# A change to a kernel

A Trainium2 kernel in raw Bass. Each change is traced through the code before it is run; then its result is given, and at the end why.

## The inputs

From the reference program:

~~~python
kernel_name = 'mk_adj_resnorm_d2_adj_r2_8d173a'
~~~

The reference program's inputs, by name, type and shape:

~~~text
x: float32 [64, 128, 256]
adj: int32 [128, 128]
L0_gnn_W_heads: float32 [4, 256, 256]
L0_gnn_a_heads: float32 [4, 512]
L0_gnn_W_out: float32 [1024, 256]
L0_gnn_a_out: float32 [512]
L0_gnn_w1: float32 [256, 256]
L0_gnn_b1: float32 [256]
L0_gnn_w2: float32 [256, 256]
L0_gnn_b2: float32 [256]
L0_gnn_ln_gamma: float32 [256]
L0_gnn_ln_beta: float32 [256]
L1_gnn_Wq: float32 [256, 256]
L1_gnn_bq: float32 [256]
L1_gnn_Wk: float32 [256, 256]
L1_gnn_bk: float32 [256]
L1_gnn_Wv: float32 [256, 256]
L1_gnn_bv: float32 [256]
L1_gnn_Wo: float32 [256, 256]
L1_gnn_bo: float32 [256]
~~~

## The kernel

This version passes the check below. Parts that the changes do not touch are left out, as marked.

~~~python
from contextlib import ExitStack
import concourse.bass as bass
from concourse import mybir
F32 = mybir.dt.float32
F32R = mybir.dt.float32r
BF16 = mybir.dt.bfloat16
I32 = mybir.dt.int32
ALU = mybir.AluOpType
ACT = mybir.ActivationFunctionType
AX = mybir.AxisListType.X
P = 128
F = 256
KC = F // P
G = 2
HA = 4
O1 = HA * F
K1 = O1 // P
HM = 8
DH = F // HM
RT = P // DH
OB = HM // RT
MASKED = -1e11
SLOPE = 0.01
EPS = 1e-5
# ... lines 25 to 39 stand in the diff
class Count:
    def __init__(self, base, step=0, turn=None):
        self.base, self.step, self.turn = base, step, turn
    def plus(self, n):
        return Count(self.base + n, self.step, self.turn)
    def times(self, n):
        return Count(self.base * n, self.step * n, self.turn)
    def half(self):
        return Count(self.base // 2, self.step // 2, self.turn)
    def value(self):
        return self.base if self.turn is None else self.turn * self.step + self.base
def build(nc, x, xT, adj, W_heads, a_heads, W_out, a_out, w1, b1, w2, b2, ln_gamma, ln_beta,
          WqT, bq, WkT, bk, WvT, bv, WoT, bo, eye, pick, pick2, out):
    NB = x.shape[0]
    NG = NB // G
    FULL = LAGS["E"] + 2
# ... lines 56 to 59 left out
    with ExitStack() as ctx:
        def sb(name, shape, dt=F32):
            return ctx.enter_context(nc.sbuf_tensor(name, shape, dt))
# ... lines 63 to 65 left out
        wf_w = parts("wf_w", [P, KC, P])
        wo_w = parts("wo_w", [P, K1, F + 2])
        w1_w = parts("w1_w", [P, KC, F])
        w2_w = parts("w2_w", [P, KC, F])
        wq_w = parts("wq_w", [P, KC, F])
        wk_w = parts("wk_w", [P, KC, F])
# ... lines 72 to 74 left out
        ident_r = sb("ident_r", [P, P], F32R)
# ... lines 76 to 81 left out
        colsum = sb("colsum", [P, F + 2])
# ... lines 83 to 88 left out
        bq_c = sb("bq_c", [P, OB])
        bk_c = sb("bk_c", [P, OB])
# ... lines 91 to 93 left out
        x_t = parts("x_t", [P, KC, G, P])
        f_t = sb("f_t", [LOW + 2 * HA, G, P], F32R)
        add_p = sb("add_p", [P, HA, G, P])
        add_max = sb("add_max", [P, HA * G])
# ... lines 98 to 103 left out
        gat_gp = parts("gat_gp", [P, G, K1, P])
        wh2 = sb("wh2", [P, G, F + 2])
        f2 = sb("f2", [P, G, 4])
        f2_t = sb("f2_t", [4, G, P], F32R)
# ... lines 108 to 114 left out
        gat2_g = shared[:, 512:1024].rearrange("p (k b n) -> p k b n", k=KC, b=G)
        y2 = shared[:, 1024:2048].rearrange("p (a b n) -> p a b n", a=2, b=G)
        gat2_gp = parts("gat2_gp", [P, KC, G, P])
        hid = sb("hid", [P, KC, G, P])
        hid_p = parts("hid_p", [P, KC, G, P])
        y = sb("y", [P, G, F])
        stats = sb("stats", [P, G, 6])
        mv = sb("mv", [P, G, 2])
# ... lines 123 to 132 left out
        x1_t = parts("x1_t", [P, KC, G, P])
        q_s = sb("q_s", [P, OB, G, P])
        k_s = sb("k_s", [P, OB, G, P])
        v_s = sb("v_s", [P, G, HM, DH + 1])
        qk_p = sb("qk_p", [P, RT, OB, G, P])
        qk_max = sb("qk_max", [P, RT, OB * G])
# ... lines 139 to 141 left out
        mha_t = parts("mha_t", [P, KC, G, P])
        stats2 = sb("stats2", [P, G, 6])
        mv2 = sb("mv2", [P, 2, G, 2])
        vare2 = sb("vare2", [P, G])
        rstd2 = sb("rstd2", [P, G])
        out_s = sb("out_s", [P, 2, G, F])
# ... lines 148 to 163 left out
        bank = {"d0": ctx.enter_context(nc.psum_tensor("d0", [P, 1024], F32)),
                "d1": ctx.enter_context(nc.psum_tensor("d1", [P, 1024], F32))}
        for name in ("b4", "b5", "b6", "b7"):
            bank[name] = ctx.enter_context(nc.psum_tensor(name, [P, 512], F32))
        def at(product):
            return bank[PLACE[product]]
# ... lines 170 to 174 left out
        pe_done = sems("ffn1_done f_t_done qk_scores_done_0 qk_scores_done_1 ffn2_done add_scores_done_0 "
                    "add_scores_done_1 wh2_done_0 wh2_done_1 wh_done_0 wh_done_1 f2_t_done add2_scores_done "
                    "p2_t_done qk_probs_t_done_0 qk_probs_t_done_1 p_t_done_0 p_t_done_1 x1_t_done gat2_done "
                    "mha_done_0 mha_done_1 gat_done_0 gat_done_1 q_done k_done mha_t_done v_done proj_done")
        act_done = sems("x_t_high hid_ready f_t_high qk_exp_0 qk_exp_1 add_exp wh_ready_0 wh_ready_1 add2_exp "
                     "p2_t_ready qk_pt_ready_0 qk_pt_ready_1 p_t_ready_0 p_t_ready_1 x1_t_high gat2_exp gat2_high "
                     "slope_0 slope_1 slope2 gat_exp_0 gat_exp_1 q_ready k_ready mha_t_high")
        dve_done = sems("x_t_low hid_high hid_low f_t_low qk_max_0 qk_max_1 qk_sub_0 qk_sub_1 y_ready y_stats y_mv "
                     "leaky_0 leaky_1 add_max_ready add_sub y_scaled y_added y1_stats y1_mv wh2_ready_0 wh2_ready_1 "
                     "f2_high f2_low add_sum_ready add_rec_ready add_norm x1_ready f2_t_ready leaky2 "
                     "add2_max_ready add2_sub add2_sum_ready add2_rec_ready add2_norm x1_t_low gat2_ready "
                     "gat2_low mha_rec_0 mha_rec_1 mha_ready_0 mha_ready_1 gat_ready_0 gat_ready_1 gat_high_0 "
                     "gat_high_1 mha_t_low v_ready y2_ready y2_stats y2_mv out_ready")
        pool_done = sems("xb_ready vare_ready rstd_ready vare1_ready rstd1_ready vare2_ready rstd2_ready x1b_ready "
# ... lines 189 to 191 left out
        stored = [ctx.enter_context(nc.semaphore(f"stored_{i}")) for i in range(2)]
# ... lines 193 to 200 left out
        def flat(t, names):
            return t.rearrange(f"p {names} -> p ({names})")
# ... lines 203 to 216 left out
        def _(sp):
# ... lines 218 to 228 left out
            def body(g, live, it):
                if "A" in live:
                    par = g["A"].base % 2
                    if g["A"].base >= 2:
                        sp.wait_ge(dve_done["x_t_low"], g["A"].plus(-1).value())
                    sp.dma_start(x_in[:, par], xT[:, g["A"].value()]).then_inc(x_landed[par], 16)
                if "B" in live:
                    par = g["B"].base % 2
                    if g["B"].base >= 2:
                        sp.wait_ge(pool_done["xb_ready"], g["B"].plus(-1).value())
                    sp.dma_start(x_res[:, par], x_groups[:, g["B"].value()]).then_inc(xres_landed[par], 16)
                if "E" in live:
                    par = g["E"].base % 2
                    sp.wait_ge(dve_done["out_ready"], g["E"].plus(1).value())
                    sp.dma_start(out_groups[:, g["E"].value()], out_s[:, par]).then_inc(stored[par], 16)
            iterations(sp, body)
            for par in range(2):
                sp.wait_ge(stored[par], 16 * (NG // 2))
        @block.tensor
        def _(pe):
            def read(product, it):
                ring = [p for p in PRODUCTS if p[1] == PLACE[product]]
                here = [p[0] for p in ring].index(product)
                for back in range(1, 8 * len(ring)):
                    _, _, stage, last_read = ring[(here - back) % len(ring)]
                    before = it.plus((here - back) // len(ring) - LAGS[stage])
                    if it.turn is not None or 0 <= before.base < NG:
                        return by_name[last_read], before.plus(1).value()
                return weights_ready, 2
            pe.wait_ge(big_landed, 16 * 5)
            pe.wait_ge(set_pool, 5)
            pe.wait_ge(set_dve, 2 * K1)
            for k in range(K1):
                mm = pe.matmul(bank["b4"][:, 0:F + 2], ones[:], stage_wo[:, k, :], start=(k == 0), stop=(k == K1 - 1))
            mm.then_inc(set_pe, 1)
            pe.wait_ge(small_landed, 16 * (len(small_w) + 12))
            for fc in range(KC):
                for oc in range(KC):
                    mm = pe.matmul(bank["b5"][:, fc:fc + 1], small_stage(0)[:, oc, fc * P:(fc + 1) * P],
                                   ones[:, 0:1], start=(oc == 0), stop=(oc == KC - 1))
            mm.then_inc(set_pe, 1)
            pe.wait_ge(weights_ready, 2)
            def split_product(dst, lhs, rhs):
                n = len(lhs[0])
                for k in range(n):
                    for i, (a, b) in enumerate(((0, 0), (0, 1), (1, 0))):
                        mm = pe.matmul(dst, lhs[a][k], rhs[b][k], start=(k == 0 and i == 0),
                                       stop=(k == n - 1 and i == 2))
                return mm
            def chunks(pair, index):
                return [[index(t, k) for k in range(KC)] for t in pair]
# ... lines 280 to 303 stand in the diff
                    pe.wait_ge(*read("qk_scores_0", it))
                    pe.wait_ge(*read("qk_scores_1", it))
                    halves = [at("qk_scores_0"), at("qk_scores_1")]
                    tiles = [halves[r // 2][:, (r % 2) * 512:(r % 2 + 1) * 512] for r in range(RT)]
                    for r in range(RT):
                        pe.matmul(tiles[r], ident_b[:], mask4[:].rearrange("p a n -> p (a n)"), start=True, stop=True)
                    for ob in range(OB):
                        for b in range(G):
                            j = ob * G + b
                            for r in range(RT):
                                rows = slice(r * DH, (r + 1) * DH)
                                mm = pe.matmul(tiles[r][:, j * P:(j + 1) * P], q_s[rows, ob, b, :], k_s[rows, ob, b, :],
                                               start=False, stop=True, skip_group_check=True)
                                if j == OB * G - 1 and r == 1:
# ... lines 318 to 335 stand in the diff
                        pe.wait_ge(*read(f"add_scores_{hp}", it))
                        ps = at(f"add_scores_{hp}")
                        by_graph = ps[:].rearrange("p (h b m) -> p b h m", h=2, b=G)
                        pe.matmul(ps[:], ident_b[:], mask4[:].rearrange("p a n -> p (a n)"), start=True, stop=True)
                        for b in range(G):
                            pe.matmul(by_graph[:, b], f_t[:, b, :], pick_r[:, 2 * hp:2 * hp + 2, :],
                                      start=False, stop=False, skip_group_check=True)
                        for h in range(2):
                            mm = pe.matmul(ps[:, h * G * P:(h + 1) * G * P], pick_r[:, HA + 2 * hp + h, :],
# ... lines 345 to 359 stand in the diff
                    for half in range(2):
                        cols = slice(half * 512, (half + 1) * 512)
                        mm = split_product(ps[:, cols], chunks(x_t, lambda t, k: t[:, k, b, :]),
                                           chunks(wh_w, lambda t, k: t[:, k, cols]))
                    mm.then_inc(pe_done[f"wh_done_{b}"], 1)
                if A:
                    wh_product(0)
                if A:
                    wh_product(1)
                if C:
                    for half in range(2):
                        pe.wait_ge(*read(f"qk_probs_t_{half}", it))
                        ps = at(f"qk_probs_t_{half}")
                        pe.wait_ge(act_done[f"qk_exp_{half}"], n_c)
                        for r in range(2):
                            for j in range(OB * G):
                                c = (r * OB * G + j) * P
                                mm = pe.transpose(ps[:, c:c + P], qk_p[:, 2 * half + r, j // G, j % G, :], ident[:])
                        mm.then_inc(pe_done[f"qk_probs_t_done_{half}"], 1)
                if A:
                    pe.wait_ge(dve_done["add_norm"], n_a)
                    for hp in range(HA // 2):
                        pe.wait_ge(*read(f"p_t_{hp}", it))
# ... lines 383 to 387 left out
                        mm.then_inc(pe_done[f"p_t_done_{hp}"], 1)
                if B:
                    pe.wait_ge(*read("f2_t", it))
                    ps = at("f2_t")
                    pe.wait_ge(dve_done["f2_low"], n_b)
# ... lines 393 to 395 left out
                if D:
                    pe.wait_ge(*read("x1_t", it))
                    ps = at("x1_t")
                    pe.wait_ge(dve_done["x1_ready"], n_d)
# ... lines 400 to 404 left out
                if B:
                    pe.wait_ge(*read("add2_scores", it))
                    ps = at("add2_scores")
                    pe.wait_ge(dve_done["f2_t_ready"], n_b)
                    pe.matmul(ps[:, 0:G * P], ident_b[:], mask4[:, 0:G, :].rearrange("p a n -> p (a n)"),
                              start=True, stop=True)
                    for b in range(G):
                        pe.matmul(ps[:, b * P:(b + 1) * P], f2_t[:, b, :], pick2_r[:, 0, :], start=False, stop=False,
                                  skip_group_check=True)
                    pe.matmul(ps[:, 0:G * P], pick2_r[:, 1, :], f2_t[:].rearrange("p b n -> p (b n)"),
                              start=False, stop=True, skip_group_check=True).then_inc(pe_done["add2_scores_done"], 1)
                if C:
                    pe.wait_ge(act_done["qk_pt_ready_1"], n_c)
                    pe.wait_ge(dve_done["v_ready"], n_c)
                    for b in range(G):
                        pe.wait_ge(*read(f"mha_{b}", it))
                        ps = at(f"mha_{b}")
                        for h in range(HM):
# ... lines 423 to 439 stand in the diff
                    pe.wait_ge(dve_done["mha_ready_1"], n_c)
                    for kc in range(KC):
                        for b in range(G):
# ... lines 443 to 448 stand in the diff
                    pe.wait_ge(dve_done["add2_norm"], n_b)
                    for b in range(G):
                        mm = pe.transpose(ps[:, b * P:(b + 1) * P], add2_p[:, b, :], ident[:])
                    mm.then_inc(pe_done["p2_t_done"], 1)
                if D:
                    pe.wait_ge(*read("v", it))
                    ps = at("v")
                    for b in range(G):
                        mm = split_product(ps[:, b * F:(b + 1) * F], chunks(x1_t, lambda t, k: t[:, k, b, :]),
                                           chunks(wv_w, lambda t, k: t[:, k, :]))
                    mm.then_inc(pe_done["v_done"], 1)
                if C:
                    pe.wait_ge(*read("proj", it))
                    ps = at("proj")
                    pe.wait_ge(act_done["mha_t_high"], n_c)
                    pe.wait_ge(dve_done["mha_t_low"], n_c)
# ... lines 465 to 468 left out
                if B:
                    pe.wait_ge(*read("gat2", it))
                    ps = at("gat2")
                    pe.wait_ge(act_done["p2_t_ready"], n_b)
# ... lines 473 to 478 left out
                if A:
                    pe.wait_ge(act_done["p_t_ready_1"], n_a)
                    pe.wait_ge(act_done["wh_ready_1"], n_a)
                    for b in range(G):
                        pe.wait_ge(*read(f"gat_{b}", it))
# ... lines 484 to 490 left out
        def _(act):
            for dst, src in ((gamma_r, ln_gamma), (beta_r, ln_beta), (b2_r, b2), (bv_r, bv), (bo_r, bo)):
                act.dma_start(dst[:], src.rearrange("(a o) -> a o", a=1).broadcast_to([P, F])).then_inc(small_landed, 16)
            for dst, src in ((b1_c, b1), (bq_c, bq), (bk_c, bk)):
                act.dma_start(dst[:], src).then_inc(small_landed, 16)
# ... lines 496 to 509 left out
            def body(g, live, it):
                A, B, D, C = ("A" in live), ("B" in live), ("D" in live), ("C" in live)
                n_a, n_b, n_d, n_c = [g[stage].plus(1).value() for stage in "ABDC"]
                if A:
                    par = g["A"].base % 2
# ... lines 515 to 517 left out
                if D:
# ... lines 519 to 522 left out
                    a.then_inc(act_done["hid_ready"], 1)
                if A:
                    act.wait_ge(pe_done["f_t_done"], n_a)
                    act.activation(f_t[:].rearrange("p b n -> p (b n)"), at("f_t")[0:LOW + 2 * HA, 0:G * P], ACT.Copy)\
                        .then_inc(act_done["f_t_high"], 1)
                if C:
                    for half in range(2):
                        act.wait_ge(dve_done[f"qk_sub_{half}"], n_c)
                        t = qk_p[:, 2 * half:2 * half + 2].rearrange("p r o b m -> p (r o b m)")
                        act.activation(t, t, ACT.Exp, scale=float(DH) ** -0.5).then_inc(act_done[f"qk_exp_{half}"], 1)
                if A:
                    for hp in range(HA // 2):
                        act.wait_ge(pe_done[f"add_scores_done_{hp}"], n_a)
                        act.activation(flat(add_p[:, 2 * hp:2 * hp + 2], "h b m"), at(f"add_scores_{hp}")[:], ACT.Copy,
                                       scale=SLOPE).then_inc(act_done[f"slope_{hp}"], 1)
                if A:
                    act.wait_ge(dve_done["add_sub"], n_a)
                    t = add_p[:].rearrange("p h b m -> p (h b m)")
                    act.activation(t, t, ACT.Exp).then_inc(act_done["add_exp"], 1)
                def wh_copy(b):
                    act.wait_ge(pe_done[f"wh_done_{b}"], n_a)
# ... lines 544 to 548 left out
                if C:
                    for half in range(2):
                        act.wait_ge(pe_done[f"qk_probs_t_done_{half}"], n_c)
                        act.activation(qk_pt[:, 2 * half:2 * half + 2].rearrange("p r o b m -> p (r o b m)"),
                                       at(f"qk_probs_t_{half}")[:], ACT.Copy)\
                            .then_inc(act_done[f"qk_pt_ready_{half}"], 1)
                if A:
                    for hp in range(2):
                        act.wait_ge(pe_done[f"p_t_done_{hp}"], n_a)
                        act.activation(add_pt[:, 2 * hp:2 * hp + 2].rearrange("p h b m -> p (h b m)"),
                                       at(f"p_t_{hp}")[:], ACT.Copy)\
                            .then_inc(act_done[f"p_t_ready_{hp}"], 1)
                if D:
                    act.wait_ge(pe_done["x1_t_done"], n_d)
                    act.activation(x1_t[0][:].rearrange("p k b n -> p (k b n)"), at("x1_t")[:], ACT.Copy)\
                        .then_inc(act_done["x1_t_high"], 1)
                if B:
                    act.wait_ge(pe_done["add2_scores_done"], n_b)
                    act.activation(flat(add2_p[:], "b m"), at("add2_scores")[:, 0:G * P], ACT.Copy, scale=SLOPE)\
                        .then_inc(act_done["slope2"], 1)
# ... lines 569 to 586 stand in the diff
                        .then_inc(act_done["p2_t_ready"], 1)
                if B:
                    act.wait_ge(pe_done["gat2_done"], n_b)
                    act.activation(gat2_e.rearrange("p k b n -> p (k b n)"), at("gat2")[:], ACT.Exp,
                                   bias=-1.0).then_inc(act_done["gat2_exp"], 1)
                if B:
                    act.wait_ge(dve_done["gat2_ready"], n_b)
                    act.activation(gat2_gp[0][:], gat2_g, ACT.Copy).then_inc(act_done["gat2_high"], 1)
                if A:
                    act.wait_ge(pe_done["gat_done_0"], n_a)
                    act.activation(gat_e[:, 0, :], at("gat_0")[:], ACT.Exp, bias=-1.0).then_inc(act_done["gat_exp_0"], 1)
                if A:
                    act.wait_ge(pe_done["gat_done_1"], n_a)
                    act.activation(gat_e[:, 1, :], at("gat_1")[:], ACT.Exp, bias=-1.0).then_inc(act_done["gat_exp_1"], 1)
            iterations(act, body)
        @block.gpsimd
        def _(pool):
# ... lines 604 to 619 left out
            def body(g, live, it):
                A, D, C, E = ("A" in live), ("D" in live), ("C" in live), ("E" in live)
                n_a, n_d, n_c, n_e = [g[stage].plus(1).value() for stage in "ADCE"]
# ... lines 623 to 625 left out
                if D:
                    par = g["D"].base % 2
                    pool.wait_ge(xres_landed[par], g["D"].half().plus(1).times(16).value())
                    for b in range(G):
                        p = pool.tensor_tensor(xb[:, b], x_res[:, par, b], beta_r[:], ALU.add)
                    p.then_inc(pool_done["xb_ready"], 1)
# ... lines 632 to 646 left out
        def _(dve):
            done = [0]
# ... lines 649 to 654 left out
            def dot(dst, u, v):
                place = done[0] % 8
                if done[0] >= 8:
                    dve.wait_ge(set_dve, done[0] - 7)
# ... lines 659 to 670 left out
            dve.wait_ge(set_dve, done[0])
            dve.tensor_copy(stage_f[:, :, 0:2 * HA], wa[:])
            dve.tensor_copy(stage_f[:, :, LOW:LOW + 2 * HA], wa[:]).then_inc(score_vectors, 1)
# ... lines 674 to 682 left out
            dve.tensor_scalar(colsum[:, 0:F], bank["b4"][:, 0:F], -1.0, None, ALU.add)
            dve.tensor_copy(colsum[:, F:F + 2], bank["b4"][:, F:F + 2])
            dve.wait_ge(set_pe, 2)
            then(dve.tensor_tensor(b1_c[:], b1_c[:], bank["b5"][:, 0:KC], ALU.subtract))
            dve.tensor_scalar(b2_r[:], b2_r[:], -1.0, None, ALU.add)
            dve.memset(add2_max[:], 0.0).then_inc(weights_ready, 1)
            def row_stats(src, stats, ready):
                for b in range(G):
                    d = dve.bn_stats(stats[:, b], src[:, b])
                d.then_inc(ready, 1)
            def mean_variance(mv, stats, ready):
                for b in range(G):
                    d = dve.bn_aggr(mv[:, b], stats[:, b])
                d.then_inc(ready, 1)
            def body(g, live, it):
                A, B, D, C, E = ("A" in live), ("B" in live), ("D" in live), ("C" in live), ("E" in live)
                n_a, n_b, n_d, n_c, n_e = [g[stage].plus(1).value() for stage in "ABDCE"]
                if E:
                    dve.wait_ge(dve_done["y2_stats"], n_e)
                if A:
                    dve.wait_ge(act_done["x_t_high"], n_a)
                    dve.tensor_tensor(flat(x_t[1][:], "k b n"), x_in[:, g["A"].base % 2], flat(x_t[0][:], "k b n").bitcast(F32),
# ... lines 705 to 710 stand in the diff
                    dve.wait_ge(dve_done["hid_high"], n_d)
                    dve.tensor_tensor(flat(hid_p[1][:], "k b n"), flat(hid[:], "k b n"),
                                      flat(hid_p[0][:], "k b n").bitcast(F32), ALU.subtract).then_inc(dve_done["hid_low"], 1)
                if A:
                    dve.wait_ge(act_done["f_t_high"], n_a)
                    low = flat(f_t[LOW:LOW + 2 * HA], "b n")
# ... lines 717 to 740 stand in the diff
                                      b2_r[:].unsqueeze(1).broadcast_to([P, G, F]), ALU.add).then_inc(dve_done["y_ready"], 1)
                    dve.wait_ge(dve_done["y_ready"], n_d)
# ... lines 743 to 770 stand in the diff
                        d = dve.scalar_tensor_tensor(out=y[:, b], in0=y[:, b], scalar=mv[:, b, 0:1], in1=gamma_r[:],
                                                     op0=ALU.subtract, op1=ALU.mult)
                    d.then_inc(dve_done["y_scaled"], 1)
                    dve.wait_ge(dve_done["y_scaled"], n_d)
                    for b in range(G):
                        d = dve.scalar_tensor_tensor(out=y[:, b], in0=y[:, b], scalar=rstd[:, b:b + 1], in1=xb[:, b],
                                                     op0=ALU.mult, op1=ALU.add)
                    d.then_inc(dve_done["y_added"], 1)
                    dve.wait_ge(dve_done["y_added"], n_d)
                    row_stats(y, stats1, dve_done["y1_stats"])
                    dve.wait_ge(dve_done["y1_stats"], n_d)
                if A:
                    dve.wait_ge(act_done["add_exp"], n_a)
                    p3 = add_p[:].rearrange("p h b m -> p (h b) m")
                    dve.tensor_reduce(add_sum[:], p3, AX, ALU.add).then_inc(dve_done["add_sum_ready"], 1)
                if D:
                    mean_variance(mv1, stats1, dve_done["y1_mv"])
                if A:
                    dve.wait_ge(dve_done["add_sum_ready"], n_a)
                    dve.reciprocal(add_rec[:], add_sum[:]).then_inc(dve_done["add_rec_ready"], 1)
                    dve.wait_ge(dve_done["add_rec_ready"], n_a)
                    dve.tensor_tensor(p3, p3, add_rec[:].unsqueeze(2).broadcast_to([P, HA * G, P]), ALU.mult)\
                        .then_inc(dve_done["add_norm"], 1)
                if B:
                    wh2_values(1)
                    dve.wait_ge(dve_done["wh2_ready_1"], n_b)
                    dve.tensor_copy(f2[:, :, 0:2].bitcast(F32R), wh2[:, :, F:F + 2]).then_inc(dve_done["f2_high"], 1)
                    dve.wait_ge(dve_done["f2_high"], n_b)
                    dve.tensor_tensor(f2[:, :, 2:4], wh2[:, :, F:F + 2], f2[:, :, 0:2], ALU.subtract)\
                        .then_inc(dve_done["f2_low"], 1)
                if D:
                    dve.wait_ge(pool_done["rstd1_ready"], n_d)
# ... lines 803 to 806 left out
                if B:
                    dve.wait_ge(pe_done["f2_t_done"], n_b)
                    dve.tensor_copy(flat(f2_t[:], "b n"), at("f2_t")[0:4, 0:G * P]).then_inc(dve_done["f2_t_ready"], 1)
                if D:
                    dve.wait_ge(act_done["x1_t_high"], n_d)
                    dve.tensor_tensor(flat(x1_t[1][:], "k b n"), at("x1_t")[:], flat(x1_t[0][:], "k b n").bitcast(F32),
                                      ALU.subtract).then_inc(dve_done["x1_t_low"], 1)
                if B:
                    dve.wait_ge(act_done["slope2"], n_b)
                    p2 = flat(add2_p[:], "b m")
                    dve.tensor_tensor(p2, at("add2_scores")[:, 0:G * P], p2, ALU.max).then_inc(dve_done["leaky2"], 1)
                    dve.wait_ge(dve_done["leaky2"], n_b)
                    dve.tensor_reduce(add2_max[:], add2_p[:], AX, ALU.max).then_inc(dve_done["add2_max_ready"], 1)
                    dve.wait_ge(dve_done["add2_max_ready"], n_b)
                    dve.tensor_tensor(add2_p[:], add2_p[:], add2_max[:].unsqueeze(2).broadcast_to([P, G, P]),
                                      ALU.subtract).then_inc(dve_done["add2_sub"], 1)
                    dve.wait_ge(act_done["add2_exp"], n_b)
                    dve.tensor_reduce(add2_sum[:], add2_p[:], AX, ALU.add).then_inc(dve_done["add2_sum_ready"], 1)
                    dve.wait_ge(dve_done["add2_sum_ready"], n_b)
                    dve.reciprocal(add2_rec[:], add2_sum[:]).then_inc(dve_done["add2_rec_ready"], 1)
                    dve.wait_ge(dve_done["add2_rec_ready"], n_b)
                    dve.tensor_tensor(add2_p[:], add2_p[:], add2_rec[:].unsqueeze(2).broadcast_to([P, G, P]),
                                      ALU.mult).then_inc(dve_done["add2_norm"], 1)
                if C:
                    for b in range(G):
                        dve.wait_ge(pe_done[f"mha_done_{b}"], n_c)
                        o3 = at(f"mha_{b}")[:, 0:HM * (DH + 1)].rearrange("p (h d) -> p h d", h=HM)
                        dve.reciprocal(mha_rec[:, b], o3[:, :, DH]).then_inc(dve_done[f"mha_rec_{b}"], 1)
                        dve.wait_ge(dve_done[f"mha_rec_{b}"], n_c)
# ... lines 836 to 838 left out
                if C:
                    dve.wait_ge(act_done["mha_t_high"], n_c)
                    dve.tensor_tensor(flat(mha_t[1][:], "k b n"), at("mha_t")[:], flat(mha_t[0][:], "k b n").bitcast(F32),
                                      ALU.subtract).then_inc(dve_done["mha_t_low"], 1)
                if D:
                    dve.wait_ge(pe_done["v_done"], n_d)
                    dve.tensor_tensor(v_s[:, :, :, 0:DH], at("v")[:].rearrange("p (b h d) -> p b h d", b=G, h=HM),
                                      bv_r[:].rearrange("p (h d) -> p h d", h=HM).unsqueeze(1)
                                      .broadcast_to([P, G, HM, DH]), ALU.add).then_inc(dve_done["v_ready"], 1)
                if C:
                    par = g["C"].base % 2
                    dve.wait_ge(pe_done["proj_done"], n_c)
                    dve.wait_ge(pool_done["x1b_ready"], n_c)
                    dve.tensor_tensor(y2[:, par], at("proj")[:].rearrange("p (b n) -> p b n", b=G), x1b[:, par],
                                      ALU.add).then_inc(dve_done["y2_ready"], 1)
                    dve.wait_ge(dve_done["y2_ready"], n_c)
                    row_stats(y2[:, par], stats2, dve_done["y2_stats"])
                if B:
# ... lines 857 to 862 stand in the diff
                                             op0=ALU.min, op1=ALU.max).then_inc(dve_done[f"gat_ready_{b}"], 1)
                    dve.wait_ge(dve_done[f"gat_ready_{b}"], n_a)
                    dve.tensor_copy(flat(gat_gp[0][:, b], "k n"), gat_g[:, b])\
# ... lines 866 to 876 stand in the diff
           L0_gnn_b2, L0_gnn_ln_gamma, L0_gnn_ln_beta, L1_gnn_Wq, L1_gnn_bq, L1_gnn_Wk, L1_gnn_bk, L1_gnn_Wv,
           L1_gnn_bv, L1_gnn_Wo, L1_gnn_bo):
    import numpy as np
    import concourse.bacc as bacc
    from concourse.bass_utils import run_bass_kernel_spmd
    pick = np.zeros((LOW + 2 * HA, 2 * HA, P), np.float32)
    for c in range(2 * HA):
        pick[[c, LOW + c], c] = 1.0
    pick2 = np.zeros((4, 2, P), np.float32)
    for c in range(2):
        pick2[[c, 2 + c], c] = 1.0
    def columns(v):
        return np.asarray(v).reshape(-1, P).T
    x_t = np.asarray(x).reshape(-1, G, P, KC, P).transpose(4, 0, 3, 1, 2).reshape(P, -1, KC * G * P)
    arrays = {
        "x": x, "xT": x_t, "adj": adj, "W_heads": L0_gnn_W_heads, "a_heads": L0_gnn_a_heads, "W_out": L0_gnn_W_out,
# ... lines 893 to 907 left out
~~~

## The check

Each version is built for the chip and then run in the instruction-level simulator with its race detector on. The run must end, and the outputs must be finite and agree with the reference within bounds. A version can fail by a data race, a semaphore race, a deadlock, NaN or inf, wrong values, a read of memory that it has not written, or a refusal by the build. The simulator fills memory that was never written with NaN and refuses most reads of bytes that still belong to an earlier tile.

## Change 1, to the kernel above

~~~diff
--- before.py
+++ after.py
@@ -25,15 +25,15 @@
 LAGS = {"A": 0, "B": 1, "D": 2, "C": 3, "E": 4}
 LOW = 32
 PRODUCTS = [
-    ("ffn1", "b5", "D", "hid_ready"), ("f_t", "b6", "A", "f_t_low"), ("qk_scores_0", "d0", "C", "qk_sub_0"),
-    ("qk_scores_1", "d1", "C", "qk_sub_1"), ("ffn2", "b7", "D", "y_ready"), ("add_scores_0", "b4", "A", "leaky_0"),
-    ("add_scores_1", "b5", "A", "leaky_1"), ("wh2_0", "b6", "B", "wh2_ready_0"), ("wh2_1", "b7", "B", "wh2_ready_1"),
+    ("qk_scores_0", "d0", "C", "qk_sub_0"), ("qk_scores_1", "d1", "C", "qk_sub_1"), ("ffn1", "b5", "D", "hid_ready"),
+    ("f_t", "b4", "A", "f_t_low"), ("wh2_0", "b6", "B", "wh2_ready_0"), ("add_scores_0", "b4", "A", "leaky_0"),
+    ("add_scores_1", "b5", "A", "leaky_1"), ("ffn2", "b7", "D", "y_ready"), ("wh2_1", "b6", "B", "wh2_ready_1"),
     ("wh_0", "d0", "A", "wh_ready_0"), ("wh_1", "d1", "A", "wh_ready_1"), ("qk_probs_t_0", "d0", "C", "qk_pt_ready_0"),
-    ("qk_probs_t_1", "d1", "C", "qk_pt_ready_1"), ("p_t_0", "b5", "A", "p_t_ready_0"),
-    ("p_t_1", "b6", "A", "p_t_ready_1"), ("f2_t", "b7", "B", "f2_t_ready"), ("x1_t", "b4", "D", "x1_t_low"),
-    ("add2_scores", "b7", "B", "leaky2"), ("mha_0", "b5", "C", "mha_ready_0"), ("mha_1", "b6", "C", "mha_ready_1"),
-    ("q", "b4", "D", "q_ready"), ("k", "b7", "D", "k_ready"), ("mha_t", "b5", "C", "mha_t_low"),
-    ("p2_t", "b4", "B", "p2_t_ready"), ("v", "b6", "D", "v_ready"), ("proj", "b5", "C", "y2_ready"),
+    ("qk_probs_t_1", "d1", "C", "qk_pt_ready_1"), ("p_t_0", "b4", "A", "p_t_ready_0"),
+    ("p_t_1", "b5", "A", "p_t_ready_1"), ("f2_t", "b7", "B", "f2_t_ready"), ("x1_t", "b6", "D", "x1_t_low"),
+    ("add2_scores", "b7", "B", "leaky2"), ("mha_0", "b4", "C", "mha_ready_0"), ("mha_1", "b5", "C", "mha_ready_1"),
+    ("q", "b6", "D", "q_ready"), ("mha_t", "b4", "C", "mha_t_low"), ("k", "b7", "D", "k_ready"),
+    ("p2_t", "b5", "B", "p2_t_ready"), ("v", "b6", "D", "v_ready"), ("proj", "b4", "C", "y2_ready"),
     ("gat2", "b7", "B", "gat2_ready"), ("gat_0", "d0", "A", "gat_ready_0"), ("gat_1", "d1", "A", "gat_ready_1"),
 ]
 PLACE = {product: place for product, place, _, _ in PRODUCTS}
@@ -280,24 +280,6 @@
             def body(g, live, it):
                 A, B, D, C = ("A" in live), ("B" in live), ("D" in live), ("C" in live)
                 n_a, n_b, n_d, n_c = [g[stage].plus(1).value() for stage in "ABDC"]
-                if D:
-                    pe.wait_ge(*read("ffn1", it))
-                    ps = at("ffn1")
-                    pe.wait_ge(act_done["gat2_high"], n_d)
-                    pe.wait_ge(dve_done["gat2_low"], n_d)
-                    for fc in range(KC):
-                        mm = split_product(ps[:, fc * F:(fc + 1) * F],
-                                           chunks(w1_w, lambda t, k: t[:, k, fc * P:(fc + 1) * P]),
-                                           chunks(gat2_gp, lambda t, k: t[:, k].rearrange("p b n -> p (b n)")))
-                    mm.then_inc(pe_done["ffn1_done"], 1)
-                if A:
-                    pe.wait_ge(*read("f_t", it))
-                    ps = at("f_t")
-                    pe.wait_ge(act_done["x_t_high"], n_a)
-                    pe.wait_ge(dve_done["x_t_low"], n_a)
-                    mm = split_product(ps[:, 0:G * P], chunks(wf_w, lambda t, k: t[:, k, :]),
-                                       chunks(x_t, lambda t, k: t[:, k].rearrange("p b n -> p (b n)")))
-                    mm.then_inc(pe_done["f_t_done"], 1)
                 if C:
                     pe.wait_ge(act_done["q_ready"], n_c)
                     pe.wait_ge(act_done["k_ready"], n_c)
@@ -318,18 +300,33 @@
                                     mm.then_inc(pe_done["qk_scores_done_0"], 1)
                     mm.then_inc(pe_done["qk_scores_done_1"], 1)
                 if D:
-                    pe.wait_ge(*read("ffn2", it))
-                    ps = at("ffn2")
-                    pe.wait_ge(dve_done["hid_low"], n_d)
-                    for b in range(G):
-                        split_product(ps[:, b * F:(b + 1) * F], chunks(hid_p, lambda t, k: t[:, k, b, :]),
-                                      chunks(w2_w, lambda t, k: t[:, k, :]))
-                        for oc in range(KC):
-                            for part in gat2_gp:
-                                mm = pe.matmul(ps[:, b * F + oc * P:b * F + (oc + 1) * P], part[:, oc, b, :], ident_r[:],
-                                               start=False, stop=(part is gat2_gp[1]),
-                                               skip_group_check=True)
-                    mm.then_inc(pe_done["ffn2_done"], 1)
+                    pe.wait_ge(*read("ffn1", it))
+                    ps = at("ffn1")
+                    pe.wait_ge(act_done["gat2_high"], n_d)
+                    pe.wait_ge(dve_done["gat2_low"], n_d)
+                    for fc in range(KC):
+                        mm = split_product(ps[:, fc * F:(fc + 1) * F],
+                                           chunks(w1_w, lambda t, k: t[:, k, fc * P:(fc + 1) * P]),
+                                           chunks(gat2_gp, lambda t, k: t[:, k].rearrange("p b n -> p (b n)")))
+                    mm.then_inc(pe_done["ffn1_done"], 1)
+                if A:
+                    pe.wait_ge(*read("f_t", it))
+                    ps = at("f_t")
+                    pe.wait_ge(act_done["x_t_high"], n_a)
+                    pe.wait_ge(dve_done["x_t_low"], n_a)
+                    mm = split_product(ps[:, 0:G * P], chunks(wf_w, lambda t, k: t[:, k, :]),
+                                       chunks(x_t, lambda t, k: t[:, k].rearrange("p b n -> p (b n)")))
+                    mm.then_inc(pe_done["f_t_done"], 1)
+                def wh2_product(b):
+                    pe.wait_ge(*read(f"wh2_{b}", it))
+                    ps = at(f"wh2_{b}")
+                    pe.wait_ge(dve_done[f"gat_high_{b}"], n_b)
+                    pe.wait_ge(pool_done[f"gat_low_{b}"], n_b)
+                    mm = split_product(ps[:, 0:F + 2], [[t[:, b, k, :] for k in range(K1)] for t in gat_gp],
+                                       [[t[:, k, :] for k in range(K1)] for t in wo_w])
+                    mm.then_inc(pe_done[f"wh2_done_{b}"], 1)
+                if B:
+                    wh2_product(0)
                 if A:
                     pe.wait_ge(dve_done["f_t_low"], n_a)
                     for hp in range(HA // 2):
@@ -345,15 +342,21 @@
                                            f_t[:].rearrange("p b n -> p (b n)"), start=False, stop=True,
                                            skip_group_check=True)
                         mm.then_inc(pe_done[f"add_scores_done_{hp}"], 1)
-                if B:
-                    for b in range(G):
-                        pe.wait_ge(*read(f"wh2_{b}", it))
-                        ps = at(f"wh2_{b}")
-                        pe.wait_ge(dve_done[f"gat_high_{b}"], n_b)
-                        pe.wait_ge(pool_done[f"gat_low_{b}"], n_b)
-                        mm = split_product(ps[:, 0:F + 2], [[t[:, b, k, :] for k in range(K1)] for t in gat_gp],
-                                           [[t[:, k, :] for k in range(K1)] for t in wo_w])
-                        mm.then_inc(pe_done[f"wh2_done_{b}"], 1)
+                if D:
+                    pe.wait_ge(*read("ffn2", it))
+                    ps = at("ffn2")
+                    pe.wait_ge(dve_done["hid_low"], n_d)
+                    for b in range(G):
+                        split_product(ps[:, b * F:(b + 1) * F], chunks(hid_p, lambda t, k: t[:, k, b, :]),
+                                      chunks(w2_w, lambda t, k: t[:, k, :]))
+                        for oc in range(KC):
+                            for part in gat2_gp:
+                                mm = pe.matmul(ps[:, b * F + oc * P:b * F + (oc + 1) * P], part[:, oc, b, :], ident_r[:],
+                                               start=False, stop=(part is gat2_gp[1]),
+                                               skip_group_check=True)
+                    mm.then_inc(pe_done["ffn2_done"], 1)
+                if B:
+                    wh2_product(1)
                 def wh_product(b):
                     pe.wait_ge(*read(f"wh_{b}", it))
                     ps = at(f"wh_{b}")
@@ -423,17 +426,18 @@
                             mm = pe.matmul(ps[:, h * (DH + 1):(h + 1) * (DH + 1)], qk_pt[:, h % RT, h // RT, b, :],
                                            v_s[:, b, h, :], start=True, stop=True)
                         mm.then_inc(pe_done[f"mha_done_{b}"], 1)
-                if D:
+                def qk_product(name, w):
                     pe.wait_ge(act_done["x1_t_high"], n_d)
                     pe.wait_ge(dve_done["x1_t_low"], n_d)
-                    for name, w, done in (("q", wq_w, pe_done["q_done"]), ("k", wk_w, pe_done["k_done"])):
-                        pe.wait_ge(*read(name, it))
-                        ps = at(name)
-                        for ob in range(OB):
-                            mm = split_product(ps[:, ob * F:(ob + 1) * F],
-                                               chunks(w, lambda t, k: t[:, k, ob * P:(ob + 1) * P]),
-                                               chunks(x1_t, lambda t, k: t[:, k].rearrange("p b n -> p (b n)")))
-                        mm.then_inc(done, 1)
+                    pe.wait_ge(*read(name, it))
+                    ps = at(name)
+                    for ob in range(OB):
+                        mm = split_product(ps[:, ob * F:(ob + 1) * F],
+                                           chunks(w, lambda t, k: t[:, k, ob * P:(ob + 1) * P]),
+                                           chunks(x1_t, lambda t, k: t[:, k].rearrange("p b n -> p (b n)")))
+                    mm.then_inc(pe_done[f"{name}_done"], 1)
+                if D:
+                    qk_product("q", wq_w)
                 if C:
                     pe.wait_ge(*read("mha_t", it))
                     ps = at("mha_t")
@@ -443,6 +447,8 @@
                             c = (kc * G + b) * P
                             mm = pe.transpose(ps[:, c:c + P], mha[:, b, kc * P:(kc + 1) * P], ident[:])
                     mm.then_inc(pe_done["mha_t_done"], 1)
+                if D:
+                    qk_product("k", wk_w)
                 if B:
                     pe.wait_ge(*read("p2_t", it))
                     ps = at("p2_t")
@@ -569,18 +575,20 @@
                     act.wait_ge(dve_done["add2_sub"], n_b)
                     t = add2_p[:].rearrange("p b m -> p (b m)")
                     act.activation(t, t, ACT.Exp).then_inc(act_done["add2_exp"], 1)
-                if D:
-                    for name, dst, bias, done, ready in (("q", q_s, bq_c, pe_done["q_done"], act_done["q_ready"]),
-                                                         ("k", k_s, bk_c, pe_done["k_done"], act_done["k_ready"])):
-                        act.wait_ge(done, n_d)
-                        for ob in range(OB):
-                            a = act.activation(dst[:, ob].rearrange("p b n -> p (b n)"), at(name)[:, ob * F:(ob + 1) * F],
-                                               ACT.Identity, bias=bias[:, ob:ob + 1])
-                        a.then_inc(ready, 1)
+                def add_bias(name, dst, bias):
+                    act.wait_ge(pe_done[f"{name}_done"], n_d)
+                    for ob in range(OB):
+                        a = act.activation(dst[:, ob].rearrange("p b n -> p (b n)"), at(name)[:, ob * F:(ob + 1) * F],
+                                           ACT.Identity, bias=bias[:, ob:ob + 1])
+                    a.then_inc(act_done[f"{name}_ready"], 1)
+                if D:
+                    add_bias("q", q_s, bq_c)
                 if C:
                     act.wait_ge(pe_done["mha_t_done"], n_c)
                     act.activation(mha_t[0][:].rearrange("p k b n -> p (k b n)"), at("mha_t")[:], ACT.Copy)\
                         .then_inc(act_done["mha_t_high"], 1)
+                if D:
+                    add_bias("k", k_s, bk_c)
                 if B:
                     act.wait_ge(pe_done["p2_t_done"], n_b)
                     act.activation(add2_pt[:].rearrange("p b n -> p (b n)"), at("p2_t")[:, 0:G * P], ACT.Copy)\
@@ -705,6 +713,17 @@
                                       ALU.subtract).then_inc(dve_done["x_t_low"], 1)
                 if E:
                     mean_variance(mv2[:, g["E"].base % 2], stats2, dve_done["y2_mv"])
+                def qk_less_max(half):
+                    dve.wait_ge(pe_done[f"qk_scores_done_{half}"], n_c)
+                    s3 = at(f"qk_scores_{half}")[:].rearrange("p (j m) -> p j m", m=P)
+                    mx = flat(qk_max[:, 2 * half:2 * half + 2], "r j")
+                    dve.tensor_reduce(mx, s3, AX, ALU.max).then_inc(dve_done[f"qk_max_{half}"], 1)
+                    dve.wait_ge(dve_done[f"qk_max_{half}"], n_c)
+                    dve.tensor_tensor(qk_p[:, 2 * half:2 * half + 2].rearrange("p r o b m -> p (r o b) m"), s3,
+                                      mx.unsqueeze(2).broadcast_to([P, 2 * OB * G, P]), ALU.subtract)\
+                        .then_inc(dve_done[f"qk_sub_{half}"], 1)
+                if C:
+                    qk_less_max(0)
                 if D:
                     dve.wait_ge(act_done["hid_ready"], n_d)
                     dve.tensor_copy(hid_p[0][:], hid[:]).then_inc(dve_done["hid_high"], 1)
@@ -717,24 +736,23 @@
                     dve.tensor_tensor(low, at("f_t")[LOW:LOW + 2 * HA, 0:G * P], low.bitcast(F32), ALU.subtract)\
                         .then_inc(dve_done["f_t_low"], 1)
                 if C:
-                    for half in range(2):
-                        dve.wait_ge(pe_done[f"qk_scores_done_{half}"], n_c)
-                        s3 = at(f"qk_scores_{half}")[:].rearrange("p (j m) -> p j m", m=P)
-                        mx = flat(qk_max[:, 2 * half:2 * half + 2], "r j")
-                        dve.tensor_reduce(mx, s3, AX, ALU.max).then_inc(dve_done[f"qk_max_{half}"], 1)
-                        dve.wait_ge(dve_done[f"qk_max_{half}"], n_c)
-                        dve.tensor_tensor(qk_p[:, 2 * half:2 * half + 2].rearrange("p r o b m -> p (r o b) m"), s3,
-                                          mx.unsqueeze(2).broadcast_to([P, 2 * OB * G, P]), ALU.subtract)\
-                            .then_inc(dve_done[f"qk_sub_{half}"], 1)
-                if E:
-                    par = g["E"].base % 2
-                    dve.wait_ge(pool_done["rstd2_ready"], n_e)
-                    if g["E"].base >= 2:
-                        dve.wait_ge(stored[par], g["E"].half().times(16).value())
-                    for b in range(G):
-                        d = dve.tensor_scalar(out_s[:, par, b], y2[:, par, b], mv2[:, par, b, 0:1], rstd2[:, b:b + 1],
-                                              ALU.subtract, ALU.mult)
-                    d.then_inc(dve_done["out_ready"], 1)
+                    qk_less_max(1)
+                if A:
+                    for hp in range(HA // 2):
+                        dve.wait_ge(act_done[f"slope_{hp}"], n_a)
+                        p2 = flat(add_p[:, 2 * hp:2 * hp + 2], "h b m")
+                        dve.tensor_tensor(p2, at(f"add_scores_{hp}")[:], p2, ALU.max)\
+                            .then_inc(dve_done[f"leaky_{hp}"], 1)
+                if A:
+                    dve.wait_ge(dve_done["leaky_1"], n_a)
+                    p3 = add_p[:].rearrange("p h b m -> p (h b) m")
+                    dve.tensor_reduce(add_max[:], p3, AX, ALU.max).then_inc(dve_done["add_max_ready"], 1)
+                def wh2_values(b):
+                    dve.wait_ge(pe_done[f"wh2_done_{b}"], n_b)
+                    dve.tensor_tensor(wh2[:, b], at(f"wh2_{b}")[:, 0:F + 2], colsum[:], ALU.subtract)\
+                        .then_inc(dve_done[f"wh2_ready_{b}"], 1)
+                if B:
+                    wh2_values(0)
                 if D:
                     dve.wait_ge(pe_done["ffn2_done"], n_d)
                     dve.tensor_tensor(y[:], at("ffn2")[:].rearrange("p (b n) -> p b n", b=G),
@@ -743,28 +761,21 @@
                     row_stats(y, stats, dve_done["y_stats"])
                     dve.wait_ge(dve_done["y_stats"], n_d)
                 if A:
-                    for hp in range(HA // 2):
-                        dve.wait_ge(act_done[f"slope_{hp}"], n_a)
-                        p2 = flat(add_p[:, 2 * hp:2 * hp + 2], "h b m")
-                        dve.tensor_tensor(p2, at(f"add_scores_{hp}")[:], p2, ALU.max)\
-                            .then_inc(dve_done[f"leaky_{hp}"], 1)
-                        if D and hp == 0:
-                            mean_variance(mv, stats, dve_done["y_mv"])
-                elif D:
-                    mean_variance(mv, stats, dve_done["y_mv"])
-                def wh2_values(b):
-                    dve.wait_ge(pe_done[f"wh2_done_{b}"], n_b)
-                    dve.tensor_tensor(wh2[:, b], at(f"wh2_{b}")[:, 0:F + 2], colsum[:], ALU.subtract)\
-                        .then_inc(dve_done[f"wh2_ready_{b}"], 1)
-                if B:
-                    wh2_values(0)
-                if A:
-                    dve.wait_ge(dve_done["leaky_1"], n_a)
                     p3 = add_p[:].rearrange("p h b m -> p (h b) m")
-                    dve.tensor_reduce(add_max[:], p3, AX, ALU.max).then_inc(dve_done["add_max_ready"], 1)
                     dve.wait_ge(dve_done["add_max_ready"], n_a)
                     dve.tensor_tensor(p3, p3, add_max[:].unsqueeze(2).broadcast_to([P, HA * G, P]), ALU.subtract)\
                         .then_inc(dve_done["add_sub"], 1)
+                if D:
+                    mean_variance(mv, stats, dve_done["y_mv"])
+                if E:
+                    par = g["E"].base % 2
+                    dve.wait_ge(pool_done["rstd2_ready"], n_e)
+                    if g["E"].base >= 2:
+                        dve.wait_ge(stored[par], g["E"].half().times(16).value())
+                    for b in range(G):
+                        d = dve.tensor_scalar(out_s[:, par, b], y2[:, par, b], mv2[:, par, b, 0:1], rstd2[:, b:b + 1],
+                                              ALU.subtract, ALU.mult)
+                    d.then_inc(dve_done["out_ready"], 1)
                 if D:
                     dve.wait_ge(pool_done["rstd_ready"], n_d)
                     for b in range(G):
@@ -857,6 +868,10 @@
                     dve.wait_ge(act_done["gat2_exp"], n_b)
                     dve.scalar_tensor_tensor(out=flat(gat2_g, "k b n"), in0=flat(gat2_e, "k b n"), scalar=1.0,
                                              in1=at("gat2")[:], op0=ALU.min, op1=ALU.max).then_inc(dve_done["gat2_ready"], 1)
+                if B:
+                    dve.wait_ge(act_done["gat2_high"], n_b)
+                    dve.tensor_tensor(flat(gat2_gp[1][:], "k b n"), flat(gat2_g, "k b n"),
+                                      flat(gat2_gp[0][:], "k b n").bitcast(F32), ALU.subtract).then_inc(dve_done["gat2_low"], 1)
                 def gat(b):
                     dve.wait_ge(act_done[f"gat_exp_{b}"], n_a)
                     dve.scalar_tensor_tensor(out=gat_g[:, b], in0=gat_e[:, b], scalar=1.0, in1=at(f"gat_{b}")[:],
@@ -866,11 +881,6 @@
                         .then_inc(dve_done[f"gat_high_{b}"], 1)
                 if A:
                     gat(0)
-                if B:
-                    dve.wait_ge(act_done["gat2_high"], n_b)
-                    dve.tensor_tensor(flat(gat2_gp[1][:], "k b n"), flat(gat2_g, "k b n"),
-                                      flat(gat2_gp[0][:], "k b n").bitcast(F32), ALU.subtract).then_inc(dve_done["gat2_low"], 1)
-                if A:
                     gat(1)
             iterations(dve, body)
 def kernel(x, adj, L0_gnn_W_heads, L0_gnn_a_heads, L0_gnn_W_out, L0_gnn_a_out, L0_gnn_w1, L0_gnn_b1, L0_gnn_w2,
~~~

### Trace

1. Hunks in order.
- PRODUCTS: ring order and banks change (`f_t` to b4, `ffn2` stays b7, `wh2_1` to b6, `p_t_*` to b4/b5, `x1_t`/`q` to b6, `mha_*` to b4/b5, `mha_t`/`proj` to b4, `p2_t` to b5).
- PE: `qk_scores` moves ahead of `ffn1` and `f_t`; `wh2_product(0)` goes before `add_scores`; `ffn2` and `wh2_product(1)` come after it.
- PE: `q`, `mha_t`, `k` replace `q`, `k`, `mha_t`.
- ACT: the bias adds split the same way around `mha_t_high`.
- DVE: `qk_less_max(0)` before `hid`, `(1)` after `f_t_low`; leaky, max and `wh2_values(0)` before `y`; the E output after `y_mv`; `gat2_low` before `gat(0)`.

2. Does each bank's ring order equal the PE issue order? `read` searches backward in ring order, so a mismatch would wait on the wrong reader.
- d0: qk_scores_0, wh_0, qk_probs_t_0, gat_0 (d1 alike).
- b4: f_t, add_scores_0, p_t_0, mha_0, mha_t, proj.
- b5: ffn1, add_scores_1, p_t_1, mha_1, p2_t.
- b6: wh2_0, wh2_1, x1_t, q, v.
- b7: ffn2, f2_t, add2_scores, k, gat2.
PE issues qk_scores, ffn1, f_t, wh2_0, add_scores, ffn2, wh2_1, wh, qk_probs_t, p_t, f2_t, x1_t, add2_scores, mha, q, mha_t, k, p2_t, v, proj, gat2, gat. Every ring is a subsequence of that list in the same order.

3. Is each named `last_read` really the last reader? f_t is read by ACT, then by DVE, which waits `f_t_high`. add_scores is read by the ACT slope copy, then by leaky after `slope_`. x1_t is read by ACT, then `x1_t_low`. mha_t likewise. ffn1 has only the ACT reader as printed by `hid_ready`; p2_t has only `p2_t_ready`. wh2_b is read by `wh2_values(b)` alone. No bank is handed over with a reader outstanding.

4. Trip 0 (A only). f_t in b4 finds no earlier product; `before.base` is negative for all, and `return weights_ready, 2` applies. b4 held the setup column sums, read by DVE into `colsum` ahead of the `memset(add2_max)` that increments `weights_ready`. PE already waits `weights_ready` 2 before the body. The Trainium skill calls VectorE strict FIFO, and the former first user of b4 relied on no more than this queue order; as a completion claim it rests on the pipeline draining between instructions, so a small doubt remains here.

5. Trip 2 (A group 2, B group 1, D group 0). ffn1 looks back in b5 to p2_t of trip 1, B group 0: `before` = 2-1-1 = 0, wait `p2_t_ready` 1. ACT made that in trip 1. wh2_0 looks back past v, q and x1_t of D (2-1-2 = -1, not live) to wh2_1 of B group 0: `wh2_ready_1` 1. Then wh2_1 waits `wh2_ready_0` 2, from this same trip. Could that cycle?

6. DVE reaches `wh2_values(0)` after leaky_0, leaky_1 and `add_max_ready`. Those need `slope_0/1`, which need `add_scores_done_*`, issued on PE before wh2_1. ACT reaches the slopes after `qk_exp_1`, which needs `qk_sub_1`; DVE issues that before leaky. `qk_sub_1` needs only PE's first block. `f_t_low`, before it on DVE, needs `f_t_high`, which ACT issues before `qk_exp_0`. `hid_low` needs `hid_ready`, needing ffn1. No edge goes back to wh2_1.

7. `y_ready` needs `ffn2_done`; PE issues ffn2 before wh2_1, and ffn2 needs `hid_low` and the previous `gat2_ready`. `add_sub` follows `y_stats`; ACT's `add_exp` waits for it, then wh copies. PE's wh_0 needs `qk_sub_0`, already made. `add_norm` follows `add_exp`, and PE's p_t needs it: no cycle.

8. The second half. PE: mha, q, mha_t, k, p2_t. ACT: slope2, add2_exp, q bias, mha_t copy, k bias, p2_t copy. DVE: x1_t_low, the add2 chain, mha, mha_t_low. q waits `x1_t_low`; mha_t waits `mha_ready_1`, which DVE gives after `add2_exp`, ahead of the q bias on ACT. k waits `leaky2` in b7; v waits `q_ready` in b6; proj waits `mha_t_low`; gat2 waits `k_ready`. All are issued earlier.

9. The tail. DVE issues `gat2_ready`, then waits `gat2_high`, then `gat(0)`. ACT issues gat2_exp, gat2_high, gat_exp_0, so the moved wait is met before `gat_exp_0` is needed. Next trip's qk_scores_0 waits `gat_ready_0` and `k_ready`, both of the former trip.

10. Does the E block's move deadlock with Pool? Pool's order is left out. DVE now issues both `y2_mv` and `y_mv` before waiting `rstd2_ready`, so Pool may take E's or D's variance first. This is weaker than before: formerly `y_mv` came after that wait.

11. Did the E wait protect some buffer from Pool? `y` is now written before `rstd2_ready`. In trip 3 E is not live, so the passing code already wrote `y` without that wait; the hidden Pool reads outside its E block cannot depend on it. `rstd2` is read later, but Pool's next write needs the next trip's `y2_mv`, issued after it. `y2` and `mv2` use group parity; E's group and C's group differ by one, so the halves of `y2` differ. `out_s` keeps its `stored[par]` wait.

12. SBUF reuse. `hid` is rewritten after ffn1; PE passed `hid_low` in the former trip's ffn2, so that read is ordered. `hid_p` is rewritten after DVE waited `ffn2_done`. `gat2_gp` is read by ffn1 and ffn2; ACT rewrites it after `gat2_ready`, which DVE gives after `ffn2_done`. `q_s`/`k_s` are rewritten after `q_done`/`k_done`, later on PE than qk_scores; the skill states that matmuls complete in program order. `gat_gp` is rewritten after DVE saw both `wh2_done`. `f_t` is rewritten after `f_t_done`, behind add_scores on PE.

13. PSUM accumulate bits. f_t, wh2, q, k and the rest fill a bank after the former product there is consumed; `start=True` therefore clears no open group. add_scores keeps its mask matmul and additions uninterrupted. Widths: wh2 258, ffn2 512, proj 512 columns, each within one 2 KiB bank.

14. Names. `pe_done[f"{name}_done"]` gives q_done and k_done, `act_done[f"{name}_ready"]` gives q_ready and k_ready; all exist. `wh2_values` and `wh2_product` are defined unconditionally before use. `p3` is rebound in the split A block. Same-engine reads keep their waits: `leaky_1` before the reduce, `add_max_ready` before the subtraction, `y_stats` before `mean_variance`. With A dead in the epilogue, `mean_variance(mv...)` still runs under `if D`.

15. Weighing: no fault found. The riskiest new access is wh2_1 overwriting b6 right behind wh2_0, closed by `pe.wait_ge(*read(f"wh2_{b}", it))` resolving to `wh2_ready_0`. Some doubt remains over hidden Pool and ACT lines. The forecast is a pass.

Verdict before the run: it passes the check (chance of passing: 92 in 100).

### Result

The version passed the check.

## Why change 1 passed

A near version failed with a data race:

~~~text
RaceCondition: Single-core race (core 0)
WRITE(mv) without proper synchronization with prior op READ(mv) which is Pool instruction #383, but this WRITE is only synchronized with Pool instructions through #377.
Prior Instruction I-3450 :  PL TensorTensor wait:S[y_mv]>=31 out=[dt.float32@vare_set:[[2, 128], [1, 2]]] in=[dt.float32@mv_set+1:[[4, 128], [2, 2]], dt.float32@eps_set:[[2, 128], [1, 2]]] op=AluOpType.add  update:S[vare_ready]++1
Current Instruction I-4337 : DVE BNStatsAggregate wait:S[y_stats]>=31 out=[dt.float32@mv_set:[[4, 128], [1, 2]]] in=[dt.float32@stats_set:[[12, 128], [1, 6]]] 
~~~

From that version to this one:

~~~diff
--- before.py
+++ after.py
@@ -744,6 +744,4 @@
                         dve.tensor_tensor(p2, at(f"add_scores_{hp}")[:], p2, ALU.max)\
                             .then_inc(dve_done[f"leaky_{hp}"], 1)
-                elif D:
-                    mean_variance(mv, stats, dve_done["y_mv"])
                 if A:
                     dve.wait_ge(dve_done["leaky_1"], n_a)
~~~

The place that could most easily have broken is `mv`, which DVE writes and Pool reads. The change moves its aggregation out of the leaky block's `if D and hp == 0` / `elif D` arms into one later block: `if D:` then `mean_variance(mv, stats, dve_done["y_mv"])`. It follows `dve.wait_ge(dve_done["y_stats"], n_d)` and runs once per D trip.

The near version still had the old `elif D` arm. With A dead and D live, that arm aggregated before this trip's `row_stats(y, stats, dve_done["y_stats"])` and incremented `y_mv` early. Pool I-3450, waiting `S[y_mv]>=31`, could then start reading `mv`. The proper aggregation, I-4337, which waits `S[y_stats]>=31`, wrote `mv` again with nothing ordering it after that read. The message names this pair. The stray call is not itself printed in it; its part follows from the diff.

In the passing version, the next write of `mv` comes a trip later, after DVE has passed `dve.wait_ge(pool_done["rstd_ready"], n_d)`. Pool's lines are left out, but the message shows Pool reading `mv` for `vare_ready`; that `rstd_ready` follows it is likely. The ordering rule comes from the code and the message.

On a chip. No chip run of this version is shown, and a pass in the simulator leaves that open.

The trace in hindsight. The forecast was right. The bank order in steps 2 and 5 and the wait chains in steps 6 to 9 carried the verdict, and they recount correctly. Step 14 touched the deciding place, "still runs under `if D`", but only as to whether the call runs; it did not ask whether it runs exactly once, nor trace Pool's read of `mv`. Step 11 covered `mv2` and `rstd2`, not `mv`. Steps 10 and 11 rested partly on Pool's left-out lines. The result settles, for the checker only, the doubts in steps 4 and 10: b4's reuse after setup, and the Pool order around `rstd2_ready`.

To carry over. When a call that increments a semaphore moves out of an `if`/`elif` pair, count its calls for each set of live stages, the epilogue included; a leftover arm can release another engine's reader before the buffer's real write.
